# A change to a kernel

A Trainium2 kernel in raw Bass. Each change is traced through the code before it is run; then its result is given, and at the end why.

## The inputs

The reference program's inputs, by name, type and shape:

~~~text
x: float32 [2, 512, 128]
ctx_1024: float32 [2, 77, 128]
mask_Bx1xSxS2_if1: int32 [2, 1, 512, 77]
g_xattn: float32 [4]
g_ffn: float32 [4]
L0_xattn_Wq: float32 [128, 128]
L0_xattn_bq: float32 [128]
L0_xattn_Wo: float32 [128, 128]
L0_xattn_bo: float32 [128]
L0_ffn_w1: float32 [128, 512]
L0_ffn_b1: float32 [512]
L0_ffn_w2: float32 [512, 128]
L0_ffn_b2: float32 [128]
L1_xattn_Wq: float32 [128, 128]
L1_xattn_bq: float32 [128]
L1_xattn_Wk: float32 [128, 8]
L1_xattn_bk: float32 [8]
L1_xattn_Wv: float32 [128, 8]
L1_xattn_bv: float32 [8]
L1_xattn_Wo: float32 [128, 128]
L1_xattn_bo: float32 [128]
L1_ffn_gate_w: float32 [16, 128]
L1_ffn_w_gate_up: float32 [16, 128, 128]
L1_ffn_w_down: float32 [16, 64, 128]
L1_ffn_shared_w_gate: float32 [352, 128]
L1_ffn_shared_w_up: float32 [352, 128]
L1_ffn_shared_w_down: float32 [128, 352]
L1_ffn_shared_gate_w: float32 [1, 128]
L2_xattn_wq: float32 [128, 128]
L2_xattn_bq: float32 [128]
L2_xattn_wk: float32 [128, 128]
L2_xattn_bk: float32 [128]
L2_xattn_wv: float32 [128, 128]
L2_xattn_bv: float32 [128]
L2_xattn_wo: float32 [128, 128]
L2_xattn_bo: float32 [128]
L2_ffn_router_w: float32 [32, 128]
L2_ffn_router_b: float32 [32]
L2_ffn_weights1: float32 [32, 128, 32]
L2_ffn_bias1: float32 [32, 32]
L2_ffn_weights2: float32 [32, 32, 128]
L2_ffn_bias2: float32 [32, 128]
L3_xattn_Wq: float32 [128, 128]
L3_xattn_Wk: float32 [128, 128]
L3_xattn_Wv: float32 [128, 128]
L3_xattn_gru_wi: float32 [384, 128]
L3_xattn_gru_wh: float32 [384, 128]
L3_xattn_gru_bi: float32 [384]
L3_xattn_gru_bh: float32 [384]
L3_xattn_slot_norm_w: float32 [128]
L3_xattn_input_norm_w: float32 [128]
L3_ffn_rhs: float32 [128, 128]
~~~

## The kernel

This version passes the check below. Parts that the changes do not touch are left out, as marked.

~~~python
from contextlib import ExitStack
import numpy as np
import concourse.bass as bass
from concourse import mybir
ALU = mybir.AluOpType
ACT = mybir.ActivationFunctionType
AX = mybir.AxisListType
F32 = mybir.dt.float32
F32R = mybir.dt.float32r
BF16 = mybir.dt.bfloat16
I32 = mybir.dt.int32
P = 128
B = 2
S = 512
D = 128
T = S // P
# ... lines 17 to 39 left out
ROUND = 1.5 * 2.0 ** 23
# ... lines 41 to 59 left out
    at, out = 0, {}
# ... lines 61 to 83 left out
SHARED = len(SHC)
# ... lines 85 to 88 left out
        self.key, self.us, self.after = key, us, after
        self.engine, self.phase, self.half, self.args = key[0], key[1], key[2], key[3:]
        self.later, self.left, self.end = 0.0, us, None
def all_steps():
    steps = {}
    def chain(b):
        def step(phase, *args, after=(), then=None, **takes):
            previous = list(after)
            for engine, us in takes.items():
                key = engine, phase, b, *args
                steps[key] = Step(key, us, previous + (then or {}).get(engine, []))
                previous = [key]
# ... lines 101 to 107 left out
def prepare_steps(step):
    at = of(PREPARATION)
    step("keys_in", 0, pe=0.3, act=0.3, dve=1.66, pool=1.7)
    step("mask_parts", dve=0.9)
    step("masks", after=[at("dve", "mask_parts")], pe=0.87, act=0.96)
    for layer in range(3):
        before = [at("dve", "values_in", layer - 1)] if layer else [at("dve", "keys_in", 0)]
        step("values_in", layer, then={"dve": before}, pe=1.4, dve=1.25)
    for layer in (1, 2):
        step("keys_in", layer, after=[at("pe", "keys_in", layer - 1)], then={"dve": [at("dve", "keys_in", layer - 1)]},
             pe=0.3, act=0.33, dve=1.22, pool=1.7)
    step("out_bias", act=0.1)
    step("out_bias", pe=0.67)
    step("out_bias", after=[at("act", "out_bias"), at("pe", "out_bias")], dve=1.7)
    step("slots_in", 0, act=2.0, dve=2.6)
    step("slots_in", 1, after=[at("dve", "slots_in", 0)], pe=0.25, act=0.3)
    step("slots_in", 2, after=[at("act", "slots_in", 1)], pe=0.55, act=0.55)
    step("slots_in", 2, dve=1.13)
    step("slots_in", 3, after=[at("act", "slots_in", 2)], pe=2.8, act=1.0)
    step("slots_in", 3, after=[at("pe", "slots_in", 3)], dve=0.3)
    step("slots_in", 4, after=[at("dve", "slots_in", 2)], pe=0.55, act=0.45)
    step("slots_in", 4, after=[at("pe", "slots_in", 4)], dve=0.2)
def half_steps(b, step):
    at, prepared = of(b), of(PREPARATION)
    def in_order(engine, phase, *args):
        return [at(engine, phase, *args[:-1], args[-1] - 1)] if args[-1] else []
    def norm(stage, after=()):
        for h in range(2):
            step("norm", stage, h, after=list(after) + in_order("dve", "norm", stage, h),
                 then={"pool": in_order("pool", "norm", stage, h)}, dve=0.62, pool=0.9)
        if stage < 7:
# ... lines 139 to 147 stand in the diff
        step(phase, c, after=after + in_order("pe", phase, c), pe=0.9 if c else 1.12,
             **({"act": 0.5} if (phase, c) == ("down2", chunks - 1) else {}))
    def attention(stage, layer):
        bias(stage)
        turn(stage)
        step("query", layer, after=[at("act", "turn", stage)], then={"act": [prepared("act", "keys_in", 0)]},
             pe=0.86, act=0.58, dve=0.65)
        for t in range(T):
            ready = [at("act", "query", layer), prepared("dve", "keys_in", layer)]
            if not layer:
                ready.append(prepared("dve", "mask_parts"))
            step("maxima", layer, t, after=ready + in_order("pe", "maxima", layer, t),
                 then={"dve": in_order("dve", "maxima", layer, t)}, pe=0.25 if layer else 0.88, dve=1.53)
        step("max_rows", layer, after=[at("dve", "maxima", layer, T - 1)], pe=0.45, act=0.5)
        for j in range(NJ):
            ready = [at("act", "max_rows", layer), at("dve", "query", layer), prepared("pool", "keys_in", layer)]
            if not layer:
                ready.append(prepared("act", "masks"))
            step("scores", layer, j, after=ready + in_order("pe", "scores", layer, j), pe=0.95 if layer else 1.95, act=1.95)
        for j in range(NJ):
            evicted = {"act": 0.5} if j == NJ - 1 else {}
            for phase, made in (("sums", 0), ("values", layer)):
                step(phase, layer, j, after=[at("act", "scores", layer, j), prepared("dve", "values_in", made)]
                     + in_order("pe", phase, layer, j), pe=0.86, **evicted)
        step("sum_rows", layer, after=[at("act", "sums", layer, NJ - 1)], pe=0.44, dve=0.92)
        step("spread", layer, after=[at("dve", "sum_rows", layer)], then={"dve": [at("act", "values", layer, NJ - 1)]},
             pe=0.44, dve=0.6)
        step("project", stage, layer, after=[at("dve", "spread", layer)], then={"dve": [at("pool", "bias", stage)]},
             pe=0.88, dve=0.65)
        norm(stage + 1, [at("dve", "project", stage, layer)])
    norm(0)
    attention(0, 0)
    bias(1)
    turn(1)
    for m in range(C0):
        step("hidden0", m, after=[at("act", "turn", 1)] + in_order("pe", "hidden0", m), pe=0.86,
             **{"act" if m % 2 else "dve": 0.62})
        down("down0", m, C0, [at("act" if m % 2 else "dve", "hidden0", m)])
    step("back", 1, after=[at("pe", "down0", C0 - 1), at("pool", "bias", 1)], dve=0.65)
    norm(2, [at("dve", "back", 1)])
    attention(2, 1)
    turn(3)
    step("gates1", after=[at("act", "turn", 3)], pe=0.92, dve=3.0, act=0.2)
    step("weights_turn", after=[at("act", "gates1")], dve=1.97, pe=0.43, act=0.5)
    for k in range(PIECES):
        step("gate", k, after=[at("act", "turn", 3)] + in_order("pe", "gate", k),
             then={"act": in_order("act", "gate", k) + ([at("dve", "up", k - 2)] if k > 1 else [])}, pe=0.86, act=0.5)
        step("up", k, after=[at("act", "turn", 3)] + in_order("pe", "up", k),
             then={"dve": in_order("dve", "up", k) + [at("act", "gate", k)]}, pe=0.86, dve=0.6)
# ... lines 197 to 199 left out
    for c in range(C1):
        step("weigh", c, after=[at("act", "weights_turn"), prepared("act", "slots_in", 0)] + in_order("pe", "weigh", c),
             then={"dve": [at("dve", "up", SHARED + c)]}, pe=0.22, dve=0.6)
        down("down1", c, C1, [at("dve", "weigh", c)])
    step("back", 3, after=[at("pe", "down1", C1 - 1)], dve=0.65)
    norm(4, [at("dve", "back_shared"), at("dve", "back", 3)])
    attention(4, 2)
    turn(5)
    step("router", after=[at("act", "turn", 5)], pe=0.92, dve=1.74)
    step("choice_turn", after=[at("dve", "router")], pe=0.43, act=0.5, dve=0.33)
    for c in range(C2):
        step("hidden2", c, after=[at("act", "turn", 5)] + in_order("pe", "hidden2", c), pe=0.86)
# ... lines 212 to 216 left out
    norm(6, [at("dve", "back", 5)])
    step("slot_rows", after=[at("pe", "down2", C2)], pool=0.4)
    for it in range(ITERS):
        new = [at("dve", "gru_end", it - 1) if it else at("dve", "norm_end", 6, 1)]
        step("square", it, after=new, act=1.1, pool=1.2)
        step("slots_turn", it, after=new, pe=0.44, act=0.5)
        step("slot_products", it, after=[at("act", "slots_turn", it), prepared("dve", "slots_in", 3)],
             then={"dve": [at("pool", "square", it)]}, pe=0.92, dve=0.39)
        step("slot_scores", it, after=[at("dve", "slot_products", it)], then={"act": [at("pool", "slot_rows")]},
             pe=0.44, dve=0.6, act=0.6)
        for i in range(3):
            reader = "act" if i < 2 else "dve"
            step("hidden", it, i, after=[at("act", "slots_turn", it), prepared("act", "slots_in", 4)]
                 + in_order("pe", "hidden", it, i), then={"act": in_order("act", "hidden", it, i)}, pe=0.89,
                 **{reader: 0.54 if i < 2 else 0.6})
        step("slot_inverse", it, after=[at("act", "slot_scores", it), prepared("act", "slots_in", 3)], dve=0.5)
        for t in range(T):
            step("gru", it, t, after=[at("dve", "slot_inverse", it)] + in_order("pe", "gru", it, t),
# ... lines 235 to 242 stand in the diff
    step("quantised", after=[at("dve", "turn", 7), prepared("dve", "slots_in", 4)], pe=0.25, dve=1.83)
def schedule():
    steps = all_steps()
    for b, tenths in LATER.items():
# ... lines 247 to 256 left out
    banks = BankTurn()
    drained, fillers, tiled = {}, {}, "whole"
# ... lines 259 to 276 left out
        _, at, st = best
# ... lines 278 to 313 left out
        bank = self.deal([("idle", None)], drained)[0][0][1]
# ... lines 315 to 317 left out
        for name, bank in dealt:
# ... lines 319 to 323 left out
def units_of(phase, b, args):
    if phase == "keys_in":
        return [(("k", *args), "act")]
    if phase == "values_in":
        return [(("v", *args, j), "dve") for j in range(NJ)]
    if phase == "masks":
        return [(("mask_t", i), "act") for i in range(B)]
    if phase == "slots_in":
        return [[], [(("pn_t",), "act")], [(("kproj",), "act"), (("vproj",), "act")],
# ... lines 333 to 339 stand in the diff
        return [(("p", args[0], b, args[1], g), "act") for g in range(LANES)]
    if phase in OF_CHUNKS:
        return [((OF_CHUNKS[phase], args[0], b), "act")] if args[1] == 0 else []
    if phase == "hidden0":
# ... lines 344 to 354 left out
    if phase == "gru":
        return [(("u", args[0], b, args[1]), "dve")]
    one = {"query": ("q", "dve"), "max_rows": ("max_t", "act"), "sum_rows": ("sum_t", "dve"), "spread": ("inv", "dve"),
           "out_bias": ("obias", "dve"), "gates1": ("gates1", "dve"), "weights_turn": ("comb_t", "act"),
# ... lines 359 to 378 left out
class Banks:
    def __init__(self, psum, filled, drained):
        self.psum, self.filled, self.drained = psum, filled, drained
        self.bank_of, self.before, self.filled_at, self.drained_at = {}, {}, {}, {}
        for phase, b, args in ORDERS["pe"]:
# ... lines 384 to 395 left out
    def bank(self, *name):
        return self.psum[:, self.bank_of[name], :]
    def full(self, *name):
        return self.filled, self.filled_at[name]
    def emptied(self, *name):
        return self.drained_at[name]
# ... lines 402 to 405 left out
def program(nc, a, out):
    with ExitStack() as ctx:
        def sb(name, shape, dt=F32):
            return ctx.enter_context(nc.sbuf_tensor(name, shape, dt))
# ... lines 410 to 444 left out
        def half(name):
            lo, hi = halves_at[name]
            return halves[:, lo:hi]
        ident = const("ident")
# ... lines 449 to 454 stand in the diff
        mask_t = sb("mask_t", [CTX, B, S], BF16)
        gain = sb("gain", [P, 8])
        gbias = sb("gbias", [P, 4, D])
        k_t = sb("k_t", [P, 3, B, CTX])
# ... lines 459 to 483 left out
        mv = sb("mv", [P, B, T, 2])
        nw = sb("nw", [P, B, 3, T])
        xn = sb("xn", [P, B, T, D])
        xn_t = sb("xn_t", [P, B, S])
# ... lines 488 to 495 left out
        wide = sb("wide", [P, B, max(C1 + len(SHC), LANES * NJ), S])
# ... lines 497 to 505 left out
        slots = xn
        pv_t, sum_t = q_u, xn_t
        lhs_q = nothot_t
# ... lines 509 to 516 left out
        tr, tz, nn, kept = by_tile(wide[:, :, 7, :]), by_tile(wide[:, :, 8, :]), by_tile(xn_t), by_tile(q_u)
# ... lines 518 to 525 left out
        drained = {"act": sem("bank_drained_by_act"), "dve": sem("bank_drained_by_dve")}
# ... lines 527 to 529 left out
        dve_step = sem("dve_step")
        pool_step = sem("pool_step")
        act_step = sem("act_step")
# ... lines 533 to 543 left out
        def per_half(name):
            return [sem(f"{name}_{b}") for b in range(B)]
        var_ready = per_half("var_ready")
        xn_rstd_ready = per_half("xn_rstd_ready")
        xn_ready = per_half("xn_ready")
        q_hi_ready = per_half("q_hi_ready")
        rinv_ready = per_half("rinv_ready")
        bias_added = per_half("bias_added")
        gap_ready = per_half("gap_ready")
        second_ready = per_half("second_ready")
        comb_ready = per_half("comb_ready")
        hot_ready = per_half("hot_ready")
        nothot_ready = per_half("nothot_ready")
        sq_ready = per_half("sq_ready")
        rstd_ready = per_half("rstd_ready")
        nmax_ready = per_half("nmax_ready")
        vw_ready = per_half("vw_ready")
        slot_rows_ready = per_half("slot_rows_ready")
# ... lines 562 to 567 stand in the diff
        stored = sem("stored")
        banks = Banks(psum, filled, drained)
        BIASED = {0: 0, 1: 1, 2: 2, 4: 3}
        GAIN_OF = [0, 4, 1, 5, 2, 6, 3, 7]
        block = ctx.enter_context(nc.Block())
        @block.sync
        def _(sp):
# ... lines 575 to 604 left out
            for b in range(B):
                sp.wait_ge(*banks.full("out", 1, b))
# ... lines 607 to 617 left out
        def _(pool):
            G = nc.gpsimd
            steps = [0]
            def link(ins):
                steps[0] += 1
                ins.then_inc(pool_step, 1)
                pool.wait_ge(pool_step, steps[0])
            def norm(b, stage, h):
                tiles = slice(2 * h, 2 * h + 2)
                pool.wait_ge(var_ready[b], 2 * stage + h + 1)
                link(G.tensor_scalar(nw[:, b, 0, tiles], mv[:, b, tiles, 1], LN_EPS, None, ALU.add))
                G.tensor_tensor(nw[:, b, 2, tiles], nw[:, b, 0, tiles], minus_half[:, tiles], ALU.pow)\
                 .then_inc(xn_rstd_ready[b], 1)
            def bias(b, stage):
                if stage == 0:
                    pool.wait_ge(*banks.emptied("obias", PREPARATION))
                pool.wait_ge(xn_ready[b], T * (stage + 1))
                G.tensor_tensor(x[:, b, :, :], x[:, b, :, :],
                                gbias[:, BIASED[stage]:BIASED[stage] + 1, :].broadcast_to([P, T, D]),
                                ALU.add).then_inc(bias_added[b], 1)
            def keys_in(b, layer):
                pool.wait_ge(k_parts, layer + 1)
                spread_keys(G, layer, k_lo, keys_lo, keys_lo_ready)
            def slot_rows(b):
                pool.wait_ge(*banks.full("y", 5, b))
                G.memset(ex[:, b, :], RMS_EPS).then_inc(slot_rows_ready[b], 1)
            def square(b, it):
                pool.wait_ge(sq_ready[b], it + 1)
# ... lines 646 to 652 stand in the diff
            G.memset(minus_half[:, :], -0.5)
            G.memset(keys_hi[:, :, :, GK:GKP].bitcast(F32), 0.0)
            G.memset(keys_lo[:, :, :, GK:GKP].bitcast(F32), 0.0)
            G.memset(minus_max[:, GK:GKP].bitcast(F32), 0.0)
            G.memset(vproj[:, :, CTX:KEYS], 0.0)
            G.memset(ctx_4[:, :, GK:GKP], 0.0)
            G.memset(mx[:, :, :, :], 0.0).then_inc(consts_made, 1)
# ... lines 660 to 666 stand in the diff
        def _(pe):
            def start_unit(*name):
                if banks.reused(*name):
                    pe.wait_ge(*banks.free(*name))
                return banks.bank(*name)
# ... lines 672 to 679 left out
            def keys_in(b, layer):
# ... lines 681 to 685 left out
            def values_in(b, layer):
# ... lines 687 to 695 left out
            def out_bias(b):
# ... lines 697 to 703 left out
            def masks(b):
# ... lines 705 to 710 left out
            def slots_in(b, i):
# ... lines 712 to 744 left out
            def turn(b, stage):
# ... lines 746 to 748 left out
                for t in range(T):
                    pe.wait_ge(xn_ready[b], T * stage + t + 1)
                    last = nc.tensor.transpose(bk[:, t * P:(t + 1) * P], (y if stage == 7 else xn)[:, b, t, :], ident)
                last.then_inc(filled, 1)
            def query(b, layer):
                bk = start_unit("q", layer, b)
                pe.wait_ge(*banks.emptied("xn_t", 2 * layer, b))
                mm(bk, w(f"attn{layer}", "wq")[:, 0:D], xn_t[:, b, :]).then_inc(filled, 1)
# ... lines 757 to 849 left out
            def hidden0(b, m):
                bk = start_unit("h0", b, m)
                if m == 0:
                    pe.wait_ge(loaded["ffn0"], 16)
                    pe.wait_ge(*banks.emptied("xn_t", 1, b))
                mm(bk, w("ffn0", "w1")[:, m * P:(m + 1) * P], xn_t[:, b, :]).then_inc(filled, 1)
            def down0(b, m):
                add_chunk(partial(m, "out", 1, b), w("ffn0", "w2"), m, P, "h0", m, b, m == C0 - 1)
            def gates1(b):
                bk = start_unit("gates1", b)
                pe.wait_ge(loaded["ffn1"], 16)
                pe.wait_ge(*banks.emptied("xn_t", 3, b))
# ... lines 862 to 865 left out
            def first_product(name, shared_weights, weights, b, k):
                bk = start_unit(name, b, k)
                if k == 0:
                    pe.wait_ge(loaded["ffn1"], 16)
                    pe.wait_ge(*banks.emptied("xn_t", 3, b))
# ... lines 871 to 894 left out
            def router(b):
                bk = start_unit("router", b)
                pe.wait_ge(loaded["ffn2"], 16)
                pe.wait_ge(*banks.emptied("xn_t", 5, b))
# ... lines 899 to 907 left out
            def hidden2(b, c):
                bk = start_unit("h2", b, c)
                if c == 0:
                    pe.wait_ge(loaded["ffn2"], 16)
                    pe.wait_ge(*banks.emptied("xn_t", 5, b))
                mm(bk, w("ffn2", "w1")[:, c * P:(c + 1) * P], xn_t[:, b, :], stop=False)
# ... lines 914 to 923 left out
            def slots_turn(b, it):
                bk = start_unit("slots_t", it, b)
                for t in range(T):
                    if it == 0:
                        pe.wait_ge(xn_ready[b], T * 6 + t + 1)
                    elif t == 0:
                        pe.wait_ge(slots_ready[b], it)
                    last = nc.tensor.transpose(bk[:, t * P:(t + 1) * P], slots[:, b, t, :], ident)
# ... lines 932 to 954 left out
            def gru(b, it, t):
                bk = start_unit("u", it, b, t)
                if t == 0:
                    if it == 0:
                        pe.wait_ge(slot_rows_ready[b], 1)
                    pe.wait_ge(vw_ready[b], it + 1)
                mm(bk[:, 0:UPDATE], ex[0:KEYS, b, t * P:(t + 1) * P], vw_s[0:KEYS, b, :]).then_inc(filled, 1)
# ... lines 962 to 968 stand in the diff
            mine = {"keys_in": keys_in, "values_in": values_in, "out_bias": out_bias, "masks": masks, "slots_in": slots_in,
                    "turn": turn, "query": query, "maxima": maxima, "max_rows": max_rows, "scores": scores, "sums": sums, "values": values,
                    "sum_rows": sum_rows, "spread": spread, "project": project, "hidden0": hidden0, "down0": down0,
                    "gates1": gates1, "gate": gate, "up": up, "weights_turn": weights_turn,
                    "weigh": weigh, "down_shared": down_shared, "down1": down1, "router": router, "choice_turn": choice_turn, "hidden2": hidden2, "choose": choose,
                    "down2": down2, "slots_turn": slots_turn, "hidden": hidden, "slot_products": slot_products,
                    "slot_scores": slot_scores, "gru": gru, "quantised": quantised}
# ... lines 976 to 978 left out
            for phase, b, args in ORDERS["pe"]:
                if ("pe", phase, b, *args) in IDLE_FILLERS:
                    keep_warm(*IDLE_FILLERS["pe", phase, b, *args])
                mine[phase](b, *args)
        @block.scalar
        def _(act):
            A = nc.scalar
            steps = [0]
            def link(ins):
                steps[0] += 1
                ins.then_inc(act_step, 1)
                act.wait_ge(act_step, steps[0])
            def empty(dst, fn, name, rows_=P, cols_=512, **kw):
                act.wait_ge(*banks.full(*name))
                A.activation(dst, banks.bank(*name)[0:rows_, 0:cols_], fn, **kw).then_inc(drained["act"], 1)
            def keys_out(layer):
                act.wait_ge(*banks.full("k", layer))
                A.activation(k_t[:, layer, :, :].rearrange("p b k -> p (b k)"), banks.bank("k", layer)[:, 0:B * CTX],
                             ACT.Identity, bias=col(f"bk{layer}")).then_inc(drained["act"], 1)
            def round_(name, dst):
                lo, hi = rounded_at[name]
                A.activation(dst[:, :], rounded_in[:, lo:hi], ACT.Copy).then_inc(rounded_ready, 1)
            def keys_in(b, layer):
# ... lines 1002 to 1004 left out
            def masks(b):
                for i in range(B):
                    empty(mask_t[:, i, :], ACT.Copy, ("mask_t", i), CTX)
            def out_bias(b):
                act.wait_ge(loaded["rows"], 16)
                A.activation(gain[:, :], row("g"), ACT.Tanh).then_inc(gain_ready, 1)
            def slots_in(b, i):
                if i == 0:
                    act.wait_ge(loaded["rounded"], 16)
                    round_("sel1", sel1)
                    for i in range(2):
                        last = A.activation(gate_bias[:, i:i + 1], col("bi", i), ACT.Identity, bias=col("bh", i))
                    last.then_inc(gate_bias_ready, 1)
                    act.wait_ge(loaded["ctx_rows"], 16)
                    for i in range(B):
                        last = A.activation(pn[:, i, :], ctx_rows[:, i, :], ACT.Square, accum_out=p_ss[:, i:i + 1])
                    last.then_inc(p_ss_ready, 1)
                elif i == 1:
                    empty(pn_t[:, :], ACT.Copy, ("pn_t",), cols_=B * CTX, scale=col("w_in"))
                elif i == 2:
                    empty(kproj[:, :], ACT.Copy, ("kproj",), cols_=B * CTX)
                    act.wait_ge(consts_made, 1)
                    act.wait_ge(*banks.full("vproj"))
                    A.activation(vproj[:, :, 0:CTX], banks.bank("vproj")[:, 0:B * CTX].rearrange("p (b k) -> p b k", b=B),
                                 ACT.Copy).then_inc(drained["act"], 1)
                elif i == 3:
                    for i in range(B):
                        empty(vw[0:KEYS, i, 0:3 * D], ACT.Copy, ("vw", i), KEYS, 3 * D)
                else:
                    empty(rscale_b[:, :], ACT.Copy, ("rscale",), cols_=D)
                    empty(hidden_bias[:, :], ACT.Copy, ("hb",), cols_=D, scale=0.5)
# ... lines 1036 to 1041 stand in the diff
                 .then_inc(q_hi_ready[b], 1)
            def max_rows(b, layer):
                empty(mx_t[:, b, :], ACT.Copy, ("max_t", layer, b))
            def scores(b, layer, j):
                for g in range(LANES):
                    empty(wide[:, b, LANES * j + g, :], ACT.Exp, ("p", layer, b, j, g), scale=DH ** -0.5)
            def sums(b, layer, j):
                if j == NJ - 1:
                    empty(sum_t[:, b, :], ACT.Copy, ("sum", layer, b))
            def values(b, layer, j):
                empty(pv_t[:, b, :], ACT.Copy, ("pv", layer, b))
            def hidden0(b, m):
                if m % 2:
                    empty(wide[:, b, m, :], ACT.Relu, ("h0", b, m), bias=col("b1", m))
            def gates1(b):
                act.wait_ge(gap_ready[b], 1)
                A.activation(route_s[:, b, 4, :], route_s[:, b, 3, :], ACT.Exp)
                A.activation(route_s[:, b, 7, :], lg[:, b, :, E1], ACT.Tanh, scale=0.5).then_inc(second_ready[b], 1)
            def gate(b, k):
# ... lines 1061 to 1063 left out
                empty(act_s[k % 2][0:r, b, :], ACT.Silu, ("gate", b, k), r)
            def weights_turn(b):
                act.wait_ge(zeros_made, 1)
                empty(comb_t[0:2 * E1, b, :], ACT.Copy, ("comb_t", b), 2 * E1)
            def choice_turn(b):
                empty(hot_t[:, b, :], ACT.Copy, ("hot_t", b), E2)
            def choose(b, c):
                if c % 2:
                    empty(wide[:, b, c, :], ACT.Relu, ("h2", b, c), bias=col("bias1", c))
            def down2(b, c):
                empty(expert_out[:, b, :], ACT.Relu, ("y", 5, b))
            def square(b, it):
                if it == 0:
                    act.wait_ge(*banks.full("y", 5, b))
                    act.wait_ge(xn_ready[b], T * 7)
                else:
                    act.wait_ge(slots_ready[b], it)
                for t in range(T):
                    last = A.activation(sq[:, b, t, :], slots[:, b, t, :], ACT.Square, accum_out=nw[:, b, 1, t:t + 1])
                last.then_inc(sq_ready[b], 1)
            def slots_turn(b, it):
                empty(slots_t[:, b, :], ACT.Copy, ("slots_t", it, b))
            def slot_scores(b, it):
# ... lines 1087 to 1089 left out
                A.activation(ex[0:CTX, b, :], banks.bank("s", it, b)[0:CTX, :], ACT.Exp, bias=nmax[0:CTX, b, 0:1],
                             accum_out=nmax[0:CTX, b, 1:2]).then_inc(drained["act"], 1)
            def hidden(b, it, i):
                act.wait_ge(*banks.full("hidden", it, b, i))
                A.activation(gates_h[:, b, :, i * D:(i + 1) * D],
                             banks.bank("hidden", it, b, i).rearrange("p (t d) -> p t d", t=T), ACT.Copy)\
                 .then_inc(drained["act"], 1)
            def gru_r(b, it):
                act.wait_ge(*banks.emptied("u", it, b, T - 1))
                A.activation(tr[:, b, :, :], gates[:, b, :, 0:D], ACT.Tanh, scale=0.5).then_inc(r_ready[b], 1)
            def gru_z(b, it):
                link(A.activation(tz[:, b, :, :], gates[:, b, :, D:2 * D], ACT.Tanh, scale=0.5))
                A.activation(tz[:, b, :, :], tz[:, b, :, :], ACT.Identity, bias=half_col[:, :], scale=0.5)\
                 .then_inc(z_ready[b], 1)
# ... lines 1104 to 1110 stand in the diff
                    "hidden": hidden, "gru_r": gru_r, "gru_z": gru_z, "gru_end": gru_end}
            for phase, b, args in ORDERS["act"]:
                mine[phase](b, *args)
        @block.vector
        def _(dve):
            V = nc.vector
            steps = [0]
            def link(ins):
                steps[0] += 1
                ins.then_inc(dve_step, 1)
                dve.wait_ge(dve_step, steps[0])
            def norm(b, stage, h):
# ... lines 1123 to 1125 left out
                for t in tiles:
                    last = V.bn_stats(stats[:, b, t, :], x[:, b, t, :])
                link(last)
                for t in tiles:
                    last = V.bn_aggr(mv[:, b, t, :], stats[:, b, t, :])
# ... lines 1131 to 1153 stand in the diff
                return tile.rearrange("p t d -> p (t d)")
            def add_out(b, stage):
                dve.wait_ge(*banks.full("out", stage, b))
                if stage in BIASED:
                    dve.wait_ge(bias_added[b], BIASED[stage] + 1)
                g = GAIN_OF[stage]
                V.scalar_tensor_tensor(flat(x[:, b, :, :]), banks.bank("out", stage, b), gain[:, g:g + 1],
                                       flat(x[:, b, :, :]), ALU.mult, ALU.add).then_inc(drained["dve"], 1)
                dve.wait_ge(*banks.emptied("out", stage, b))
            def keys_in(b, layer):
# ... lines 1164 to 1169 left out
                V.tensor_tensor(k_lo[:, layer, :, :], k_t[:, layer, :, :], k_hi[:, layer, :, :].bitcast(F32),
                                ALU.subtract).then_inc(k_parts, 1)
# ... lines 1172 to 1176 left out
            def mask_parts(b):
# ... lines 1178 to 1182 left out
            def out_bias(b):
# ... lines 1184 to 1189 left out
                dve.wait_ge(*banks.full("obias", PREPARATION))
                for i, stage in enumerate((0, 2, 4)):
                    g, at_ = GAIN_OF[stage], BIASED[stage]
                    last = V.scalar_tensor_tensor(gbias[:, at_, :], banks.bank("obias", PREPARATION)[:, i * D:(i + 1) * D],
                                                  gain[:, g:g + 1], gbias[:, at_, :], ALU.mult, ALU.add)
                last.then_inc(drained["dve"], 1)
            def values_in(b, layer):
# ... lines 1197 to 1201 left out
                for j in range(NJ):
                    dve.wait_ge(*banks.full("v", layer, j))
# ... lines 1204 to 1209 left out
            def slots_in(b, i):
# ... lines 1211 to 1223 left out
                elif i == 2:
# ... lines 1225 to 1229 left out
                    V.tensor_scalar(rq[:, :], rq[:, :], ROUND, 127.0, ALU.subtract, ALU.min).then_inc(rq_ready, 1)
                elif i == 3:
                    dve.wait_ge(*banks.full("kq"))
                    V.tensor_scalar(kq[:, :], banks.bank("kq")[:, 0:B * CTX], col("w_slot"), D ** -0.5, ALU.mult,
                                    ALU.mult).then_inc(drained["dve"], 1)
                elif i == 4:
                    dve.wait_ge(*banks.full("rq_t"))
                    V.tensor_scalar(rhs_q[:, :], banks.bank("rq_t")[:, 0:D], -127.0, None, ALU.max)\
                     .then_inc(drained["dve"], 1)
            def query(b, layer):
                dve.wait_ge(q_hi_ready[b], layer + 1)
                V.scalar_tensor_tensor(q_lo[:, b, :], banks.bank("q", layer, b), col(f"bq{layer}"),
                                       q_hi[:, b, :].bitcast(F32), ALU.add, ALU.subtract).then_inc(drained["dve"], 1)
            def maxima(b, layer, t):
                if layer == 0 and t == 0:
                    dve.wait_ge(consts_made, 1)
                for g in range(LANES):
                    dve.wait_ge(*banks.full("max", layer, b, t, g))
# ... lines 1248 to 1250 left out
            def sum_rows(b, layer):
                dve.wait_ge(*banks.full("sum_t", layer, b))
# ... lines 1253 to 1258 left out
            def spread(b, layer):
                dve.wait_ge(*banks.emptied("pv", layer, b))
                dve.wait_ge(*banks.full("inv", layer, b))
# ... lines 1262 to 1265 left out
            def hidden0(b, m):
                if m % 2 == 0:
                    dve.wait_ge(*banks.full("h0", b, m))
# ... lines 1269 to 1278 left out
            def gates1(b):
                rev = const("rev16").unsqueeze(1).broadcast_to([P, T, E1])
                dve.wait_ge(*banks.full("gates1", b))
# ... lines 1282 to 1291 left out
                V.tensor_tensor(gap, second, top, ALU.subtract).then_inc(gap_ready[b], 1)
# ... lines 1293 to 1307 left out
            def up(b, k):
                r, at_ = (SHC[k][1], C1 + k) if k < SHARED else (P, k - SHARED)
                dve.wait_ge(*banks.emptied("gate", b, k))
                dve.wait_ge(*banks.full("up", b, k))
                V.tensor_tensor(wide[0:r, b, at_, :], act_s[k % 2][0:r, b, :], banks.bank("up", b, k)[0:r, :], ALU.mult)\
                 .then_inc(drained["dve"], 1)
            def weigh(b, c):
                dve.wait_ge(*banks.emptied("up", b, SHARED + c))
                dve.wait_ge(*banks.full("e_w", b, c))
# ... lines 1317 to 1326 left out
            def back_shared(b):
                dve.wait_ge(*banks.full("s_out", b))
# ... lines 1329 to 1333 left out
            def router(b):
                rev = const("rev32").unsqueeze(1).broadcast_to([P, T, E2])
                dve.wait_ge(*banks.full("router", b))
                V.tensor_tensor(lg[:, b, :, :], banks.bank("router", b)[:, 0:T * E2].rearrange("p (t e) -> p t e", t=T),
                                row("router_b").unsqueeze(1).broadcast_to([P, T, E2]), ALU.add)\
# ... lines 1339 to 1342 left out
            def choice_turn(b):
                dve.wait_ge(zeros_made, 1)
                dve.wait_ge(*banks.emptied("hot_t", b))
                V.tensor_scalar(nothot_t[0:E2, b, :], hot_t[:, b, :], 1.0, -MASKED, ALU.subtract, ALU.mult)\
                 .then_inc(nothot_ready[b], 1)
            def choose(b, c):
                if c % 2 == 0:
                    dve.wait_ge(*banks.full("h2", b, c))
                    V.tensor_scalar(wide[:, b, c, :], banks.bank("h2", b, c), col("bias1", c), 0.0, ALU.add, ALU.max)\
                     .then_inc(drained["dve"], 1)
            def slot_products(b, it):
                dve.wait_ge(*banks.full("st", it, b))
                dve.wait_ge(rstd_ready[b], it + 1)
                V.tensor_tensor(products[:, b, :, :],
                                banks.bank("st", it, b)[:, 0:T * CTX].rearrange("p (t k) -> p t k", t=T),
                                nw[:, b, 2, :].unsqueeze(2).broadcast_to([P, T, CTX]), ALU.mult).then_inc(drained["dve"], 1)
            def slot_scores(b, it):
                dve.wait_ge(*banks.full("s", it, b))
                V.tensor_reduce(nmax[0:CTX, b, 0:1], banks.bank("s", it, b)[0:CTX, :], AX.X, ALU.max, negate=True)\
                 .then_inc(nmax_ready[b], 1)
            def hidden(b, it, i):
                if it == 0:
                    dve.wait_ge(*banks.emptied("hb"))
                dve.wait_ge(*banks.full("hidden", it, b, i))
                V.scalar_tensor_tensor(gates_h[:, b, :, 2 * D:3 * D],
                                       banks.bank("hidden", it, b, i).rearrange("p (t d) -> p t d", t=T), 0.5,
                                       hidden_bias[:, :].unsqueeze(1).broadcast_to([P, T, D]), ALU.mult, ALU.add)\
                 .then_inc(drained["dve"], 1)
            def slot_inverse(b, it):
# ... lines 1372 to 1377 left out
            def gru(b, it, t):
                u = banks.bank("u", it, b, t)
                inverse = route_s[:, b, 1, t:t + 1]
# ... lines 1381 to 1383 left out
                dve.wait_ge(*banks.full("u", it, b, t))
                link(V.reciprocal(inverse, u[:, 3 * D:3 * D + 1]))
                V.scalar_tensor_tensor(gates[:, b, t, :], u[:, 0:3 * D], inverse, gates_h[:, b, t, :], ALU.mult, ALU.add)\
                 .then_inc(drained["dve"], 1)
            def gru_r(b, it):
                dve.wait_ge(r_ready[b], it + 1)
# ... lines 1390 to 1401 stand in the diff
                dve.wait_ge(slots_ready[b], ITERS)
                g = GAIN_OF[6]
# ... lines 1404 to 1413 stand in the diff
                dve.wait_ge(*banks.full("out", 7, b))
                for t in range(T):
                    last = V.scalar_tensor_tensor(xn[:, b, t, :], banks.bank("out", 7, b)[:, t * P:(t + 1) * P],
                                                  route_s[:, b, 3, t:t + 1], rscale_b[:, :], ALU.mult, ALU.mult)
                last.then_inc(drained["dve"], 1)
# ... lines 1419 to 1431 stand in the diff
            for phase, b, args in ORDERS["dve"]:
                mine[phase](b, *args)
def _constants():
    part = np.arange(P)
# ... lines 1436 to 1457 left out
def _side_by_side(m, n=P):
    k = -(-m.shape[0] // n)
    full = np.zeros((k * n,) + m.shape[1:], m.dtype)
    full[:m.shape[0]] = m
    return full.reshape(k, n, -1).transpose(1, 0, 2).reshape(n, -1)
def _layout(i):
# ... lines 1464 to 1466 left out
    def grouped(m, rest=0.0):
        m = filled(m, GROUPS * VALUES).reshape(m.shape[:-1] + (GROUPS, VALUES))
        m = np.concatenate([m, np.full(m.shape[:-1] + (2 * G3,), rest, m.dtype)], -1)
# ... lines 1470 to 1511 left out
~~~

## The check

Each version is built for the chip and then run in the instruction-level simulator with its race detector on. The run must end, and the outputs must be finite and agree with the reference within bounds. A version can fail by a data race, a semaphore race, a deadlock, NaN or inf, wrong values, a read of memory that it has not written, or a refusal by the build. The simulator fills memory that was never written with NaN and refuses most reads of bytes that still belong to an earlier tile. The race detector takes semaphore waits and drains, with what follows from them, as order. Queue order serves between TensorE's matmuls and transposes, except in the row-tile case below; on another engine it does not order a compute instruction's write after an earlier compute instruction's read, whatever the distance. It also counts as data races, when nothing orders them, two engines on one PSUM bank and 32-partition quadrant, reads included; two matmuls from different row tiles of one tiling mode into one bank and quadrant; and two Pool instructions in which different Q7 cores both read or both write the same 16 partitions, the cores being counted from each operand's start partition. A wait on an engine's compute instruction covers its earlier compute instructions. Most reads of SBUF or PSUM bytes last written under another tensor's name are refused, padding included.

## Change 1, to the kernel above

~~~diff
--- before.py
+++ after.py
@@ -139,9 +139,13 @@
             for h in range(2):
                 step("norm_end", stage, h, after=[at("pool", "norm", stage, h)] + in_order("dve", "norm_end", stage, h), dve=0.51)
         else:
-            step("norm_end", stage, 1, after=[at("pool", "norm", stage, 1)], dve=3.87)
+            step("norm_end", stage, 1, after=[at("pool", "norm", stage, 1)], dve=0.1)
+            step("scaled", after=[at("dve", "norm_end", stage, 1)], act=1.0, dve=2.1)
     def turn(stage):
-        step("turn", stage, after=[at("dve", "norm_end", stage, 1)], pe=0.44, **{"act" if stage < 7 else "dve": 0.55})
+        if stage < 7:
+            step("turn", stage, after=[at("dve", "norm_end", stage, 1)], pe=0.44, act=0.55)
+        else:
+            step("turn", stage, after=[at("dve", "scaled")], pe=0.44, act=0.55, dve=0.25)
     def bias(stage):
         step("bias", stage, after=[at("dve", "norm_end", stage, 1), prepared("dve", "out_bias")], pool=1.2)
     def down(phase, c, chunks, after):
@@ -235,8 +239,8 @@
                  then={"dve": [at("act", "hidden", it, 1), at("dve", "hidden", it, 2)] + in_order("dve", "gru", it, t)},
                  pe=0.65, dve=0.69)
         step("gru_r", it, after=[at("dve", "gru", it, T - 1)], act=0.53, dve=1.3)
-        step("gru_z", it, after=[at("dve", "gru", it, T - 1)], act=1.23, dve=0.6)
-        step("gru_end", it, after=[at("dve", "gru_r", it)], then={"dve": [at("dve", "gru_z", it)]}, act=0.53, dve=1.3)
+        step("gru_z", it, after=[at("dve", "gru", it, T - 1)], act=1.23, pool=1.27)
+        step("gru_end", it, after=[at("dve", "gru_r", it)], then={"dve": [at("pool", "gru_z", it)]}, act=0.53, dve=1.3)
     step("slots_back", after=[at("dve", "gru_end", ITERS - 1)], dve=0.65)
     norm(7, [at("dve", "slots_back")])
     turn(7)
@@ -333,7 +337,7 @@
                 [(("kq",), "dve"), (("vw", 0), "act"), (("vw", 1), "act")],
                 [(("rq_t",), "dve"), (("rscale",), "act"), (("hb",), "act")]][args[0]]
     if phase == "turn":
-        return [(("xn_t", args[0], b), "dve" if args[0] == 7 else "act")]
+        return [(("xn_t", args[0], b), "act")]
     if phase == "maxima":
         return [(("max", args[0], b, args[1], g), "dve") for g in range(LANES)]
     if phase == "scores":
@@ -449,6 +453,7 @@
         ident16, sel2 = half("ident16"), half("sel2")
         key_of = half("key_of")[0:CTX, :]
         half_col = sb("half_col", [P, 1])
+        round_col = sb("round_col", [P, 1])
         zeros16 = sb("zeros16", [P, P], BF16)
         sel1 = sb("sel1", [P, C1 * P], F32R)
         mask_b16 = sb("mask_b16", [P, B, T, CTX], BF16)
@@ -562,6 +567,10 @@
         r_ready = per_half("r_ready")
         n_in_ready = per_half("n_in_ready")
         z_ready = per_half("z_ready")
+        kept_ready = per_half("kept_ready")
+        centre_ready = per_half("centre_ready")
+        scaled_ready = per_half("scaled_ready")
+        lhs_ready = per_half("lhs_ready")
         n_ready = per_half("n_ready")
         slots_ready = per_half("slots_ready")
         x_final = per_half("x_final")
@@ -646,7 +655,11 @@
                 link(G.tensor_scalar(nw[:, b, 0, :], nw[:, b, 1, :], 1.0 / D, RMS_EPS, ALU.mult, ALU.add))
                 G.tensor_tensor(nw[:, b, 2, :], nw[:, b, 0, :], minus_half[:, :], ALU.pow)\
                  .then_inc(rstd_ready[b], 1)
+            def gru_z(b, it):
+                pool.wait_ge(z_ready[b], it + 1)
+                G.tensor_tensor(kept[:, b, :, :], tz[:, b, :, :], slots[:, b, :, :], ALU.mult).then_inc(kept_ready[b], 1)
             G.memset(half_col[:, :], 0.5)
+            G.memset(round_col[:, :], -ROUND)
             G.memset(zeros16[:, :], 0.0)
             G.memset(nmax[:, :, 2:3], 1.0)
             G.memset(vw[:, :, 3 * D:UPDATE], 1.0)
@@ -660,7 +673,7 @@
             G.memset(comb_t[:, :, :].bitcast(F32), 0.0)
             G.memset(nothot_t[:, :, :], 0.0).then_inc(zeros_made, 1)
             pool.wait_ge(consts_made, 1)
-            mine = {"norm": norm, "bias": bias, "keys_in": keys_in, "square": square, "slot_rows": slot_rows}
+            mine = {"norm": norm, "bias": bias, "keys_in": keys_in, "square": square, "slot_rows": slot_rows, "gru_z": gru_z}
             for phase, b, args in ORDERS["pool"]:
                 mine[phase](b, *args)
         @block.tensor
@@ -962,7 +975,7 @@
             def quantised(b):
                 bk = start_unit("out", 7, b)
                 pe.wait_ge(*banks.emptied("rq_t"))
-                pe.wait_ge(*banks.emptied("xn_t", 7, b))
+                pe.wait_ge(lhs_ready[b], 1)
                 for t in range(T):
                     last = mm(bk[:, t * P:(t + 1) * P], lhs_q[:, b, t * P:(t + 1) * P], rhs_q[:, :])
                 last.then_inc(filled, 1)
@@ -1036,6 +1049,14 @@
             def turn(b, stage):
                 if stage < 7:
                     empty(xn_t[:, b, :], ACT.Copy, ("xn_t", stage, b))
+                else:
+                    empty(lhs_q[:, b, :], ACT.Identity, ("xn_t", 7, b), bias=round_col[:, :])
+            def scaled(b):
+                act.wait_ge(centre_ready[b], 1)
+                for t in range(T):
+                    last = A.activation(xn[:, b, t, :], x[:, b, t, :], ACT.Identity, bias=nw[:, b, 0, t:t + 1],
+                                        scale=nw[:, b, 2, t:t + 1])
+                last.then_inc(scaled_ready[b], 1)
             def query(b, layer):
                 act.wait_ge(*banks.full("q", layer, b))
                 A.activation(q_hi[:, b, :], banks.bank("q", layer, b), ACT.Identity, bias=col(f"bq{layer}"))\
@@ -1104,7 +1125,7 @@
             def gru_end(b, it):
                 act.wait_ge(n_in_ready[b], it + 1)
                 A.activation(nn[:, b, :, :], tr[:, b, :, :], ACT.Tanh).then_inc(n_ready[b], 1)
-            mine = {"keys_in": keys_in, "masks": masks, "out_bias": out_bias, "slots_in": slots_in, "turn": turn,
+            mine = {"keys_in": keys_in, "masks": masks, "out_bias": out_bias, "slots_in": slots_in, "turn": turn, "scaled": scaled,
                     "query": query, "max_rows": max_rows, "scores": scores, "sums": sums, "values": values,
                     "hidden0": hidden0, "gates1": gates1, "gate": gate, "weights_turn": weights_turn, "choice_turn": choice_turn,
                     "choose": choose, "down2": down2, "square": square, "slots_turn": slots_turn, "slot_scores": slot_scores,
@@ -1131,23 +1152,22 @@
                 last.then_inc(var_ready[b], 1)
             def norm_end(b, stage, h):
                 dve.wait_ge(xn_rstd_ready[b], 2 * stage + h + 1)
-                for t in range(2 * h, 2 * h + 2) if stage < 7 else range(T):
-                    last = V.tensor_scalar(xn[:, b, t, :], x[:, b, t, :], mv[:, b, t, 0:1], nw[:, b, 2, t:t + 1],
-                                           ALU.subtract, ALU.mult)
-                    if stage < 7:
-                        last.then_inc(xn_ready[b], 1)
-                if stage < 7:
+                if stage == 7:
+                    V.scalar_tensor_tensor(nw[:, b, 0, :], mv[:, b, :, 0], -1.0, nw[:, b, 2, :], ALU.mult, ALU.mult)\
+                     .then_inc(centre_ready[b], 1)
                     return
-                link(last)
+                for t in range(2 * h, 2 * h + 2):
+                    V.tensor_scalar(xn[:, b, t, :], x[:, b, t, :], mv[:, b, t, 0:1], nw[:, b, 2, t:t + 1],
+                                    ALU.subtract, ALU.mult).then_inc(xn_ready[b], 1)
+            def scaled(b):
+                dve.wait_ge(scaled_ready[b], 1)
                 amax, scale, inverse = (route_s[:, b, i, :] for i in (2, 3, 4))
                 link(V.tensor_reduce(amax, xn[:, b, :, :], AX.X, ALU.max, apply_absolute_value=True))
                 link(V.tensor_scalar(scale, amax, 1e-12, 1.0 / 127.0, ALU.max, ALU.mult))
                 link(V.reciprocal(inverse, scale))
                 for t in range(T):
-                    last = V.tensor_scalar(y[:, b, t, :], xn[:, b, t, :], inverse[:, t:t + 1], ROUND, ALU.mult, ALU.add)
-                link(last)
-                V.tensor_scalar(y[:, b, :, :], y[:, b, :, :], ROUND, 127.0, ALU.subtract, ALU.min)\
-                 .then_inc(xn_ready[b], T)
+                    V.tensor_scalar(y[:, b, t, :], xn[:, b, t, :], inverse[:, t:t + 1], ROUND, ALU.mult, ALU.add)\
+                     .then_inc(xn_ready[b], 1)
             def lane_heads(g):
                 return slice(g * LANE, (g + 1) * LANE, DH)
             def flat(tile):
@@ -1390,12 +1410,11 @@
                 link(V.tensor_tensor(tr[:, b, :, :], tr[:, b, :, :], gates_h[:, b, :, 2 * D:3 * D], ALU.mult))
                 V.tensor_tensor(tr[:, b, :, :], tr[:, b, :, :], gates[:, b, :, 2 * D:3 * D], ALU.add)\
                  .then_inc(n_in_ready[b], 1)
-            def gru_z(b, it):
-                dve.wait_ge(z_ready[b], it + 1)
-                V.tensor_tensor(kept[:, b, :, :], tz[:, b, :, :], slots[:, b, :, :], ALU.mult)
             def gru_end(b, it):
                 dve.wait_ge(n_ready[b], it + 1)
                 link(V.scalar_tensor_tensor(nn[:, b, :, :], tz[:, b, :, :], 1.0, nn[:, b, :, :], ALU.subtract, ALU.mult))
+                dve.wait_ge(z_ready[b], it + 1)
+                dve.wait_ge(kept_ready[b], it + 1)
                 V.tensor_tensor(slots[:, b, :, :], kept[:, b, :, :], nn[:, b, :, :], ALU.subtract)\
                  .then_inc(slots_ready[b], 1)
             def slots_back(b):
@@ -1404,10 +1423,8 @@
                 link(V.scalar_tensor_tensor(flat(x[:, b, :, :]), flat(slots[:, b, :, :]), gain[:, g:g + 1],
                                             flat(x[:, b, :, :]), ALU.mult, ALU.add))
             def turn(b, stage):
-                if stage == 7:
-                    dve.wait_ge(*banks.full("xn_t", 7, b))
-                    V.tensor_scalar(lhs_q[:, b, :], banks.bank("xn_t", 7, b), -127.0, None, ALU.max)\
-                     .then_inc(drained["dve"], 1)
+                dve.wait_ge(*banks.emptied("xn_t", 7, b))
+                V.tensor_scalar(lhs_q[:, b, :], lhs_q[:, b, :], -127.0, 127.0, ALU.max, ALU.min).then_inc(lhs_ready[b], 1)
             def quantised(b):
                 g = GAIN_OF[7]
                 dve.wait_ge(*banks.emptied("rscale"))
@@ -1419,13 +1436,13 @@
                 dve.wait_ge(*banks.emptied("out", 7, b))
                 V.scalar_tensor_tensor(flat(x[:, b, :, :]), flat(xn[:, b, :, :]), gain[:, g:g + 1],
                                        flat(x[:, b, :, :]), ALU.mult, ALU.add).then_inc(x_final[b], 1)
-            mine = {"norm": norm, "norm_end": norm_end, "keys_in": keys_in, "mask_parts": mask_parts, "values_in": values_in,
+            mine = {"norm": norm, "norm_end": norm_end, "scaled": scaled, "keys_in": keys_in, "mask_parts": mask_parts, "values_in": values_in,
                     "out_bias": out_bias, "slots_in": slots_in, "query": query, "maxima": maxima, "sum_rows": sum_rows, "spread": spread,
                     "project": project,
                     "hidden0": hidden0, "back": back, "gates1": gates1, "weights_turn": weights_turn,
                     "back_shared": back_shared, "up": up, "weigh": weigh, "router": router, "choice_turn": choice_turn,
                     "choose": choose, "slot_products": slot_products, "slot_scores": slot_scores, "hidden": hidden,
-                    "slot_inverse": slot_inverse, "gru": gru, "gru_r": gru_r, "gru_z": gru_z, "gru_end": gru_end,
+                    "slot_inverse": slot_inverse, "gru": gru, "gru_r": gru_r, "gru_end": gru_end,
                     "slots_back": slots_back,
                     "turn": turn, "quantised": quantised}
             V.memset(idle_t, 0.0).then_inc(idle_made, 1)
~~~

### Trace

1. The diff, in order.
 - Step model: `norm_end` 7 shrinks, a new step `scaled` uses act then dve, and `turn` 7 becomes pe, act, dve.
 - Step model: `gru_z` becomes act then pool, and dve `gru_end` depends on pool `gru_z`.
 - `units_of`: bank `xn_t` 7 is drained by act.
 - New buffer `round_col` [128,1]; new semaphores `kept_ready`, `centre_ready`, `scaled_ready`, `lhs_ready`, one per half.
 - Pool: `gru_z` writes `kept`; memset of `round_col`.
 - PE: `quantised` waits on `lhs_ready`.
 - ACT: `turn` 7 writes `lhs_q`; `scaled` writes `xn`.
 - DVE: `norm_end` 7 writes `nw[:, b, 0, :]`; `scaled` quantises into `y`; `gru_z` is gone; `gru_end` gains two waits; `turn` clamps `lhs_q` in place.

2. `round_col`. Pool writes it before the memset of `mx` that carries `consts_made`. ACT `slots_in` 2 runs `act.wait_ge(consts_made, 1)`. Does it come before ACT `turn` 7? PE `slots_turn` leads to `slot_products`, whose step needs `slots_in` 3, and that follows act `slots_in` 2. A wait on a Pool instruction covers its earlier ones, so the bytes are written and ordered.

3. `norm_end` 7. The DVE wait value is 2*7+1+1 = 16. Pool increments `xn_rstd_ready` twice per stage over eight stages, so 16 needs both halves of the tiles. The operands `mv[:, b, :, 0]`, `nw[:, b, 2, :]` and the output are all [128,4], in fp32 SBUF. The overwrite of row 0 meets Pool's `pow` read of row 0; that `pow` is the instruction that increments, so the wait orders it. Row 0 becomes (mean * -1) * rstd.

4. ACT `scaled`. It waits for `centre_ready` 1, then computes x*rstd - mean*rstd for t = 0, 1, 2, 3 with [128,1] pointer bias and scale, which the Trainium skill's "ScalarE: Activation LUTs" allows. `x` was written in DVE `slots_back` under `link`, before `centre_ready`. `xn` is also `slots`. Its last readers are DVE `slots_back` (linked), Pool `gru_z` (DVE waited for `kept_ready`), PE `slots_turn` and ACT `square` (both finish before the gates do). All precede `centre_ready`. Algebraically the value is the old one, apart from fp32 rounding.

5. DVE `scaled`. It waits for `scaled_ready` 1, set by the last of the four activations. The reduce, scale and reciprocal are each linked. The four writes to `y` each increment `xn_ready`: stages 0 to 6 give 28, then 29, 30, 31, 32. PE waits for T*7+t+1 = 29 to 32 before each transpose, so tile t is complete when read. DVE alone increments this semaphore. No wait on an intermediate value can be met by another writer.

6. The offset. `y` now carries ROUND + k, about 12582912 ± 127. The old code put the same sum in `y` before subtracting, so `y` holds it exactly as fp32. A transpose moves it unchanged. ACT then computes x*1 + (-ROUND) as one fp32 multiply-add, giving k exactly. `lhs_q` then holds integers up to 127 in size, and the clamp to [-127, 127] equals the old two clamps. `inverse` belongs to the same row, so k does not exceed 127 by more than rounding.

7. `lhs_q` and its bank. The last earlier readers of `nothot_t` are the PE `choose` products, done before `down2`'s bank is full, which ACT awaited. ACT fills `lhs_q`, incrementing `drained["act"]`; `units_of` agrees on act. DVE waits for `emptied("xn_t", 7, b)`, clamps, and sets `lhs_ready`; PE waits for 1. Each step is called once per half, and DVE `turn` has no step below stage 7. No second reader of the PSUM bank remains.

8. Final writes. DVE `quantised` overwrites `xn` only after bank `out` 7 is full, which follows `lhs_ready` and hence the DVE reads of `xn`. `x` is overwritten after `scaled_ready`, so ACT's read is complete.

9. Pool `gru_z`. It waits for `z_ready` it+1, set by ACT's second `tz` instruction. It reads `tz` and `slots`, writes `kept`; all SBUF, so legal for Pool. For it = 0, ACT awaited `xn_ready` 28 in `square`, so `slots` is settled. For it = 1, ACT awaited `slots_ready` 1, set by the DVE instruction that read the old `kept`. `q_u` as `pv_t` was last read in attention 2, long before. For the last trip the counts are ITERS on both sides. DVE overwrites `slots` only after `kept_ready` it+1. Both operands start at partition 0, so each Q7 core keeps its own partitions.

10. DVE `gru_end`. The linked instruction reads `tz`, yet `dve.wait_ge(z_ready[b], it + 1)` stands after it. The removed DVE `gru_z` used to supply that wait earlier. Is the read ordered? It waits for `n_ready`, set by ACT `gru_end`. If ACT `gru_z` precedes ACT `gru_end` on the queue, that wait covers both `tz` writes. In the step model ACT `gru_z` is ready directly after dve `gru` T-1, while ACT `gru_end` also needs act `gru_r` (0.53) and dve `gru_r` (1.3). So `gru_z` becomes ready at least 1.83 earlier and also has the longer tail. The order `gru_z` then `gru_end` is expected.

11. ACT `gru_z` has no wait on `gates`; it leans on `gru_r`, which waits for `emptied("u", it, b, T - 1)`. Both become ready together. Could the new step times swap them? Let L be the tail from dve `gru_end`. Old tails: `gru_r` 0.53+1.3+0.53 = 2.36+L, `gru_z` 1.23+0.6 = 1.83+L. New `gru_z`: 1.23+1.27 = 2.5+L. If the scheduler ranks by tail and charges little for a handoff, `gru_z` would go first and read `gates` unordered. The `gru_r` path has one more handoff, so a charge above 0.14 keeps it first. The ranking lines are left out; this stays open.

12. Deadlock. Every new wait has a step edge: pool `gru_z` after act `gru_z`, dve `gru_end` after pool `gru_z`, dve `scaled` after act `scaled`, act `scaled` after `norm_end`, dve `turn` after act `turn`, PE `quantised` after dve `turn`. Orders drawn from these edges cannot form a cycle. The tables `mine` gain `scaled` on ACT and DVE and `gru_z` on Pool.

13. Weighing. No printed line gives a certain fault. The riskiest new access is the DVE read of `tz` ahead of its `z_ready` wait, closed by `dve.wait_ge(n_ready[b], it + 1)` with ACT `gru_z` earlier on the queue. The remaining doubt is a swap of ACT `gru_r` and `gru_z`, which would be a data race. The forecast is a pass with that reservation.

Verdict before the run: it passes the check (chance of passing: 70 in 100).

### Result

The version failed with a data race.

~~~text
RaceCondition: Single-core race (core 0)
WRITE(wide) without proper synchronization with prior op READ(wide) which is Activation instruction #187, but this WRITE is only synchronized with Activation instructions through #185.
Prior Instruction I-3119 : ACT Activation out=[dt.float32@wide_set+4096:[[12288, 128], [1, 512]]] in=[dt.float32@wide_set+4736:[[12288, 128], [384, 4], [1, 128]], 0, 0.5, 0] func=ActivationFunctionType.Tanh  update:S[act_step]++1
Current Instruction I-4147 : DVE TensorScalarPtr wait:S[dve_step]>=99 out=[dt.float32@wide_set+4608:[[12288, 128], [1, 384]]] in=[dt.float32@psum_set+1024:[[4096, 128], [1, 384]], dt.float32@route_s_set+4:[[64, 128], [1, 1]], dt.float32@wide_set:[[12288, 128], [1, 384]]] op0=AluOpType.mult reverse0=False op1=AluOpType.add reverse1=False apply_transpose=False is_tensor_scalar_addr=False is_scalar_tensor_tensor=True is_tensor_tensor_scan=False negate_second_output=False  update:S[bank_drained_by_dve]++1
~~~

## Trying a fix

Step 11 left this open. Activation #187 is `gru_z` reading `gates` at 4736 (4608 + `D`) for half 0; I-4147 is `gru` writing tile 0 at 4608, synchronized only through #185. `gru_z` needs its own `emptied("u", it, b, T - 1)` wait; step 10's late `z_ready` wait moves forward too.

~~~diff
--- before.py
+++ after.py
@@ -1120,4 +1120,5 @@
                 A.activation(tr[:, b, :, :], gates[:, b, :, 0:D], ACT.Tanh, scale=0.5).then_inc(r_ready[b], 1)
             def gru_z(b, it):
+                act.wait_ge(*banks.emptied("u", it, b, T - 1))
                 link(A.activation(tz[:, b, :, :], gates[:, b, :, D:2 * D], ACT.Tanh, scale=0.5))
                 A.activation(tz[:, b, :, :], tz[:, b, :, :], ACT.Identity, bias=half_col[:, :], scale=0.5)\
@@ -1413,6 +1414,6 @@
             def gru_end(b, it):
                 dve.wait_ge(n_ready[b], it + 1)
+                dve.wait_ge(z_ready[b], it + 1)
                 link(V.scalar_tensor_tensor(nn[:, b, :, :], tz[:, b, :, :], 1.0, nn[:, b, :, :], ALU.subtract, ALU.mult))
-                dve.wait_ge(z_ready[b], it + 1)
                 dve.wait_ge(kept_ready[b], it + 1)
                 V.tensor_tensor(slots[:, b, :, :], kept[:, b, :, :], nn[:, b, :, :], ALU.subtract)\
~~~

With the added wait, `gru_z` reads `gates` only after all four tiles are written, whichever of `gru_r` and `gru_z` comes first; `z_ready` then orders the next trip's writes after that read. The step model already has `gru_z` after dve `gru` T-1, and `gru_end` after pool `gru_z`, so neither wait adds a cycle. No count changes. The remaining risk is a fault hidden in the quantisation tail, whose aliases are partly left out. Chance of passing: 85 in 100.

The patched version passed the check.

The patched version passed the check; it was not run on a chip. The wait in ACT `gru_z` cures the fault, since its read now follows all four tile writes in either queue order, and the wait orders only what that read needs. The moved `z_ready` wait is not proven by this run, which tested both hunks together; while `gru_z` precedes `gru_end` on ACT, `n_ready` already gives that order.

## Why change 1 failed

The rule is the check's: two accesses to the same bytes from different engines, one of them a write, need an order that follows from semaphore waits or drains. A write of the next iteration cannot be meant, because DVE `gru_end` waits for `z_ready`, which covers the activation named. Before the change only the wait in `gru_r` protected the read, and only while `gru_r` came first in the queue; the message shows that `gru_z` now came first, since behind `gru_r` its read would follow the four writes. That the new tails caused the swap is inferred, because the ranking lines are left out. The Trainium skill's "Trainium Architecture — The Big Picture" calls such unsynced access a real hazard, so a chip could compute `tz` from stale gates (not run).

The trace in hindsight. Step 11 reached the real place, and its figures recount correctly: 2.36 for `gru_r`, 1.83 before and 2.50 after for `gru_z`. It then called the matter open, and step 13 forecast a pass with that doubt as a mere reservation. The printed step model already showed enough to ask for a wait: both ACT steps depend only on dve `gru` T-1, no edge orders them, and the change reverses their tails before any charge for handoffs.

Step 13 also ranked the wrong access as riskiest. The early DVE read of `tz` is covered by `n_ready` while `gru_z` precedes `gru_end` on ACT, and the message does not name it. The early read of `gates` had no line to close it once the order flipped. Step 10 closed on an expected order, not on a wait; the patched version puts the `z_ready` wait before that read, so it no longer leans on the order.

To carry over. When a change edits step durations or dependencies that set an engine's order, check each step on that engine that has no wait of its own and borrows one from a neighbour. A borrowed wait holds only while the neighbour comes first in the queue, so where no edge or other wait fixes that, check the order that the change produces or give the step its own wait.
